# A change to a kernel

A Trainium2 kernel in raw Bass. Each change is traced through the code before it is run; then its result is given, and at the end why.

## The inputs

From the reference program:

~~~python
kernel_name = 'mk_gnn_resnorm_d4_gnn_r8_e485f1'
~~~

The reference program's inputs, by name, type and shape:

~~~text
x: float32 [12500, 128]
src: int32 [212500]
dst: int32 [212500]
edge_attr_128: float32 [212500, 128]
edge_weight: float32 [212500]
L0_gnn_W_self: float32 [128, 128]
L0_gnn_b_self: float32 [128]
L0_gnn_W_neigh: float32 [128, 128]
L0_gnn_b_neigh: float32 [128]
L0_gnn_scale: float32 [256]
L0_gnn_offset: float32 [256]
L1_gnn_W1_0: float32 [128, 32]
L1_gnn_b1_0: float32 [32]
L1_gnn_g1_0: float32 [32]
L1_gnn_be1_0: float32 [32]
L1_gnn_W2_0: float32 [32, 128]
L1_gnn_b2_0: float32 [128]
L1_gnn_g2_0: float32 [128]
L1_gnn_be2_0: float32 [128]
L1_gnn_W1_1: float32 [128, 32]
L1_gnn_b1_1: float32 [32]
L1_gnn_g1_1: float32 [32]
L1_gnn_be1_1: float32 [32]
L1_gnn_W2_1: float32 [32, 128]
L1_gnn_b2_1: float32 [128]
L1_gnn_g2_1: float32 [128]
L1_gnn_be2_1: float32 [128]
L2_gnn_W: float32 [384, 128]
L2_gnn_b: float32 [128]
L2_gnn_gamma: float32 [128]
L2_gnn_beta: float32 [128]
L3_gnn_kernel: float32 [128, 128]
L3_gnn_kernel_attention: float32 [256, 1]
~~~

## The kernel

This version passes the check below. Parts that the changes do not touch are left out, as marked.

~~~python
from contextlib import ExitStack
import numpy as np
import concourse.bass as bass
from concourse import mybir
ALU = mybir.AluOpType
ACT = mybir.ActivationFunctionType
F32 = mybir.dt.float32
BF16 = mybir.dt.bfloat16
F16 = mybir.dt.float16
I32 = mybir.dt.int32
U16 = mybir.dt.uint16
ONLY_DVE = (mybir.EngineType.DVE,)
ONLY_PE = (mybir.EngineType.PE,)
P = 128
BANK = 512
class RankSems:
    def __init__(self, sem, row_in):
        self.hi, self.given, self.plain = sem("rank_hi"), sem("rank_given"), sem("rank_plain")
        self.made, self.rows, self.stored = sem("rank_made"), sem("rank_rows"), sem("rank_stored")
# ... lines 20 to 34 left out
        self.done, self.stored = sem("self_done"), sem("self_stored")
# ... lines 36 to 41 left out
class SumSems:
    def __init__(self, sem, lo, own):
        self.lo = lo
        self.oht, self.smm, self.staged, self.hot = sem("z_oht"), sem("z_smm"), sem("z_staged"), sem("z_hot")
        self.pst, self.oh, self.mm, self.acc = own["pst"], own["oh"], own["mm"], own["acc"]
        self.own, self.ownc = sem("z_own"), [sem("z_ownc0"), sem("z_ownc1")]
class PassSems:
    def __init__(self, nth, first, own, got, got0):
# ... lines 50 to 55 left out
        self.acc = own["acc"]
# ... lines 57 to 88 left out
        self.done, self.half, self.batched = nth * steps, nth * (steps // 2) * 16, nth * batches
        self.add, self.var, self.std, self.rdy, self.ch = own["add"], own["var"], own["std"], own["rdy"], own["ch"]
# ... lines 91 to 98 left out
        self.sums = sem("gin_sums")
# ... lines 100 to 110 left out
def wait(eng, sem, value):
    if not isinstance(value, int) or value > 0:
        eng.wait_ge(sem, value)
class Chain:
    def __init__(self, eng, sem):
        self.eng, self.sem, self.base, self.n = eng, sem, 0, 0
# ... lines 117 to 121 left out
    def sync(self):
        wait(self.eng, self.sem, self.base + self.n)
# ... lines 124 to 126 left out
def gnn_program(nc, t, out):
    x, src, dst = t["x"], t["src"], t["dst"]
    edge_attr, edge_weight = t["edge_attr_128"], t["edge_weight"]
    N, D = x.shape
    E = src.shape[0]
    H = t["L1_gnn_W1_0"].shape[1]
    NB = -(-N // P)
# ... lines 134 to 140 left out
    G = 4
    RING = 8
    BODY = G * RING
    TILES = -(-((E + NB * (P - 1)) // P) // BODY) * BODY
    GROUPS = TILES // G
# ... lines 146 to 149 left out
    HROW = D + 2
    ACCW = 132
# ... lines 152 to 185 left out
    with ctx:
# ... lines 187 to 227 left out
        acc = big[:, 0:NB * ACCW]
        side = big[:, NB * ACCW:2 * NB * ACCW]
        p_all = side[:, 0:NP]
        z_all = side[:, 0:NB * H]
        y_all = acc[:, 0:NP]
        acc_t = acc[:, 0:SPANS * SPAN]
# ... lines 234 to 275 left out
        ps = ctx.enter_context(nc.psum_tensor("ps", [P, 8, BANK], F32))
# ... lines 277 to 299 left out
        earlier = take((CG * P,), BF16)
# ... lines 301 to 305 left out
        take = carver(acc, 0)
# ... lines 307 to 315 left out
        junk_x = acc[:, NP:NP + P // 2 + SG * LOOK // 2].bitcast(BF16)
        x_all = acc[:, 0:NP].rearrange("p (b f) -> p b f", f=D)
# ... lines 318 to 375 left out
        rows = take((RING * G * HROW,))
        pst = take((RING, G, FA))
        onehot = take((4, G, P))
# ... lines 379 to 410 left out
        acc_b = acc[:, 0:NP].rearrange("p (b f) -> p b f", f=D)
        x3 = side[:, 0:NP].rearrange("p (b f) -> p b f", f=D)
        sums4 = acc.rearrange("p (b f) -> p b f", f=ACCW)
# ... lines 414 to 435 left out
        ranks = RankSems(sem, lo_in)
        order = ScatterSems(sem)
        own = SelfSems(sem)
        pairs = PairSems(sem)
        s_pay = [sem(f"s_pay{k}") for k in range(3)]
        got = [sem(f"got{h}") for h in range(RING)]
        attr_in_sems = [sem(f"attr_in{h}") for h in range(4)]
        simple = {k: sem(f"sum_{k}") for k in ("zero", "pst", "oh", "mm", "acc")}
        names = ("pst", "oh", "mm", "acc", "oht")
        KEY_ROWS = [16 * len(range(k, SGROUPS + 1, 4)) for k in range(4)]
        per_pass = ITERS * G * 16
        per_lo = GROUPS // 4 * 16
        per_sum = QUADS // 4 * 16
        p0 = PassSems(0, 0, simple, got, 0)
        sums = SumSems(sem, lo_in, simple)
        p3 = MlpSems({"zero": simple["zero"]} | {k: sem(f"p3_{k}") for k in names + ("tr", "trc", "hmm", "var", "std", "hch", "hid", "msg")},
                     got, [per_pass] * RING, lo_in, [n + 2 * per_sum for n in KEY_ROWS], attr_in_sems)
        p4 = AttentionSems({"zero": simple["zero"]} | {k: sem(f"p4_{k}") for k in names + ("smm", "sc", "exp")},
                           got, [2 * per_pass] * RING, lo_in, [n + 2 * per_sum + per_lo for n in KEY_ROWS])
        n0 = FirstNodeSems(sem)
        BATCH = [(0, 1)] + [(s, s + 2) for s in range(1, NSTEPS - 1, 2)] + [(NSTEPS - 1, NSTEPS)]
        BATCH_OF = [b for b, (first, last) in enumerate(BATCH) for s in range(first, last)]
        SHARE = {2: [2] * NSTEPS, 3: [3] * NSTEPS, 4: [0] * (NSTEPS - 1) + [4]}
        X1_IN = [(NSTEPS - k + 2) // 3 * 16 for k in range(3)]
        nodes = {k: sem(f"node_{k}") for k in ("add", "var", "std", "rdy", "ch", "nrm", "xnew", "st", "tab0", "tab1",
                                               "ptr", "ptrc", "pmm", "pev", "tr")}
        n2, n3, n4 = (NodeSems(nodes, nth, NSTEPS, len(BATCH)) for nth in range(3))
        gin = GinSems(sem)
        edges_a_v = edges_a.rearrange("(t p) f -> p t f", p=P)
        attr_v = edge_attr[0:EC * P, :].rearrange("(p t) f -> p t f", p=P)
        PAY = (0, 64, 448, TILES)
        ATTR_TOTAL = SGROUPS // 2 * 16 * SG
        FILLED = 16 * ((TILES - COLS) // FILL_A)
        TAIL = SGROUPS
        PREP_AT, BIAS_AT, OWN_AT, OWN_GAP, FOLD_AT = 26, 30, 40, 8, 154
        assert OWN_AT + OWN_GAP * (NSTEPS - 1) < FOLD_AT - 2
        LIST_AT, CMP_AT = 50, 74
        ACT_HOT, LATE = 2, 3
        BATCHES = QB // 4
        assert BATCHES * 4 == QB and BATCHES + 6 <= NSTEPS + 2
        def look_bank(q):
            return ps[:, (2, 3, 6, 7)[q % 4], :]
        def unread(q, j):
            w = (j % CG + 1) * P
            if j < CG - 1:
                at = (0, P, 3 * P, 6 * P)[j]
                return asked[:, q % 2, at:at + w]
            region, at = {4: (junk_w, 0), 9: (junk_w, 5 * P), 6: (junk_w, 10 * P), 8: (junk_s, 0), 7: (junk_s, 4 * P), 5: (junk_x, 0)}[j]
            return region[:, at:at + w]
        def columns_in(l, k, u):
            return u * 2 + (GROUPS + l * (QUADS // 4 + 1) + k // 4 + 1)
        def hots_of_act(l, k, u):
            return u * (4 * ACT_HOT) + (l * (QUADS // 4) + k // 4) * (2 * ACT_HOT) + 2 * (k % 4) + 2
        def turn_bank(i):
            return bank_slot((i - 3) % 2)[:, 2 * BANK:3 * BANK]
        def got_rows(b):
            return got_side[:, b, :] if b < SIDE_B else got_work[:, b - SIDE_B, :]
        def blocks_of(table, s):
            return table[bass.ds(s * (BSTEP * P), BSTEP * P), :].rearrange("(b p) f -> p b f", p=P)
        def laps(eng, first, last, step):
            with eng.Fori(first, last) as i:
                for k in range(RING):
                    step(i * RING + k, k, i)
        def run_steps(eng, steps, unroll, lag, step):
            first = max(1, -(-lag // unroll))
            for s in range(first * unroll):
                step(s, s % unroll, s // unroll)
            with eng.Fori(first, steps // unroll) as i:
                for k in range(unroll):
                    step(i * unroll + k, k, i)
            for s in range(steps, steps + lag):
                step(s, s % unroll, s // unroll)
# ... lines 508 to 522 stand in the diff
            return (k - lag) % unroll, u + (k - lag) // unroll
        def load_blocks(eng_type, blk, g, tiles=G):
            _, v = nc.values_load_multi_w_load_instructions(
                blk[0:1, bass.ds(g * tiles, tiles)], eng_type, min_val=0, max_val=NB - 1,
                skip_runtime_bounds_check_because="each tile belongs to one of the NB blocks")
            return v
        def hidden_bank(k):
            return ps[:, (2, 3, 6, 7)[k % 4], :]
        y_bank = ps[:, 4:6, :].rearrange("p a b -> p (a b)")[:, 0:BSTEP * D]
        turned_bank = ps[:, 6:8, :].rearrange("p a b -> p (a b)")[:, 0:BSTEP * D]
        def bank_slot(k):
            return ps[:, 4 * k:4 * k + 4, :].rearrange("p a b -> p (a b)")
        block = ctx.enter_context(nc.Block())
        weight_loads = [
            (raw[:, 0, :], t["L0_gnn_W_self"]), (raw[:, 1, :], t["L0_gnn_W_neigh"]),
            (raw[:, 2, :], t["L3_gnn_kernel"]), (kaug[:, 0:D], t["L3_gnn_kernel"]),
            (ka[:, 0:1], t["L3_gnn_kernel_attention"][0:P, :]), (ka[:, 1:2], t["L3_gnn_kernel_attention"][P:2 * P, :]),
            (raw_bias[:, 0:D], t["L0_gnn_b_self"].partition_broadcast(P)),
            (raw_bias[:, D:2 * D], t["L0_gnn_b_neigh"].partition_broadcast(P)),
            (scale0[:, :], t["L0_gnn_scale"].partition_broadcast(P)),
            (raw_offs, t["L0_gnn_offset"].partition_broadcast(P)),
            (wc[:, :, :], t["L2_gnn_W"].rearrange("(k p) f -> p k f", p=P)),
            (b2c[:, :], t["L2_gnn_b"].partition_broadcast(P)),
            (gamma2[:, :], t["L2_gnn_gamma"].partition_broadcast(P)),
            (beta2[:, :], t["L2_gnn_beta"].partition_broadcast(P)),
        ]
        for l in range(2):
            weight_loads += [(w1[l][:, :], t[f"L1_gnn_W1_{l}"]), (w2[l][:, :], t[f"L1_gnn_W2_{l}"])]
            for c, v in enumerate(("b1", "g1", "be1")):
                weight_loads.append((col_h[l][:, c:c + 1], t[f"L1_gnn_{v}_{l}"].rearrange("(f o) -> f o", o=1)))
            for c, v in enumerate(("b2", "g2", "be2")):
                weight_loads.append((col_d[l][:, c:c + 1], t[f"L1_gnn_{v}_{l}"].rearrange("(f o) -> f o", o=1)))
        PREP = 9
        WIN = 16 * len(weight_loads)
        def x1_in(sp):
            for s in range(NSTEPS):
                wait(sp, n2.add, s - 2)
                sp.dma_start(xin[:, s % 3], blocks_of(x1_tab, s)).then_inc(n0.xl[s % 3], 16)
                if s >= 5:
                    table_out(sp, n2, s - 5)
            for s in range(NSTEPS - 5, NSTEPS):
                table_out(sp, n2, s)
        def table_out(sp, n, s):
            if n is n2:
                tab, row = q_tab, tabrow[:, s % 2, 0:BSTEP * D].rearrange("p (b f) -> p b f", f=D)
            else:
                tab, row = h_tab, tabrow[:, s % 2].rearrange("p (b f) -> p b f", f=HROW)
            sp.wait_ge(n.pev, n.done + s + 1)
            sp.dma_start(blocks_of(tab, s), row).then_inc(n.tab[s % 2], 16)
        def result_out(sp):
            for s in range(NSTEPS):
                sp.wait_ge(n4.nrm, n4.done + s + 1)
                row, at = s * BSTEP * P, s * BSTEP
                if s < NSTEPS - 1:
                    sp.dma_start(blocks_of(out, s), x3[:, at:at + BSTEP, :]).then_inc(n4.st, 16)
                else:
                    sp.wait_ge(n4.xnew, 2 * NSTEPS + 1)
                    full, part = N // P - at, N % P
                    sp.dma_start(out[row:row + full * P, :].rearrange("(b p) f -> p b f", p=P), x3[:, at:at + full, :]).then_inc(n4.st, 16)
                    sp.dma_start(out[row + full * P:N, :], x3[0:part, at + full, :]).then_inc(n4.st, 16)
        @block.sync
        def _(sp):
            sp.wait_ge(s_init, 1)
            for view, arr, there in ((key_i[0], src, s_srcin), (key_i[1], dst, s_dstin), (wt, edge_weight, s_keyin)):
                sp.dma_start(view[:, 0:EC], arr[0:EC * P].rearrange("(p t) -> p t", p=P)).then_inc(there, 16)
                sp.dma_start(view[0:ETAIL, EC:COLS],
                             arr[EC * P:E].rearrange("(p o) -> p o", o=1)).then_inc(there, 16)
            for dst_ap, src_ap in weight_loads:
                sp.dma_start(dst_ap, src_ap).then_inc(s_win, 16)
            sp.wait_ge(s_const, FILL)
            for c in range(COLS, TILES, FILL_A):
                sp.dma_start(edges_a_v[:, c:c + FILL_A, :], fill_a).then_inc(s_fill, 16)
            sp.wait_ge(ranks.stored, 32)
# ... lines 596 to 614 left out
            sp.wait_ge(p0.acc, TILES)
# ... lines 616 to 628 left out
            def edge_in(p, attrs):
                def step(s, k, u):
                    if attrs:
                        wait(sp, p.tr, s - 3)
                        sp.dma_start(attr[:, k % 4], edges_a_v[:, bass.ds(s * G, G), 0:D]).then_inc(p.attr[k % 4], 16)
                    wait(sp, p.oht, s - 3)
                    sp.dma_start(lo_bc[:, k % 4, :], lo_rows[bass.ds(s * (G * P), G * P)].partition_broadcast(P)).then_inc(p.lo[k % 4], 16)
                run_steps(sp, GROUPS, RING, 0, step)
            def pair_in(l):
                def step(s, k, u):
                    wait(sp, sums.oht, s + (l * QUADS - 3))
                    sp.dma_start(pair_bc[:, k % 4, :], pair_lo[bass.ds(s * (4 * P), 4 * P)].partition_broadcast(P)).then_inc(sums.lo[k % 4], 16)
                run_steps(sp, QUADS, RING, 0, step)
# ... lines 642 to 653 left out
            sp.wait_ge(sums.acc, TILES + 2 * PAIR_GROUPS)
# ... lines 655 to 665 left out
        def _(pool):
# ... lines 667 to 742 left out
            gathers(p0, x, D, pay_a_i, p0.mm, 0, rows)
# ... lines 744 to 754 left out
            gathers(p3, q_tab, D, pay_a_i, p3.hmm, 0, rows)
            pool.wait_ge(p3.acc, TILES)
            pool.memset(tabrow, 1.0).then_inc(p4.zero, 1)
            for s in range(NSTEPS):
                pool.wait_ge(n3.nrm, n3.done + s + 1)
                pool.wait_ge(n3.xnew, n3.done + s + 1)
                pool.memset(acc[:, s * BSTEP * D:(s + 1) * BSTEP * D if s < NSTEPS - 1 else NB * ACCW], 0.0).then_inc(p4.zero, 1)
            for k in range(2):
                pool.wait_ge(n3.tab[k], n3.half + NSTEPS // 2 * 16)
            gathers(p4, h_tab, HROW, pay_a_i, p4.mm, 0, rows)
        @block.scalar
        def _(act):
# ... lines 767 to 774 left out
            for n in range(2):
# ... lines 776 to 778 left out
                act.activation(to[:, 0:full, :], of[:, 0:full, :], ACT.Copy).then_inc(o.rows, 1)
                act.activation(to[0:part, full, :], of[0:part, full, :], ACT.Copy).then_inc(o.rows, 1)
            act.wait_ge(o.rows, 4)
# ... lines 782 to 869 left out
            def message_out(l):
                def columns(first, k):
                    act.activation(pair_at[:, k * 4:k * 4 + 16], pair_dst[:, bass.ds(first * 4, 16)], ACT.Copy).then_inc(sums.pst, 1)
                def step(s, k, u):
                    act.wait_ge(sums.smm, s + (l * QUADS + 1))
                    wait(act, sums.mm, s + (GROUPS + l * QUADS - 3))
                    act.activation(pair_msg[:, k % 4, :], ps[:, k % 4, 0:4 * H3], ACT.Copy).then_inc(sums.staged, 1)
                    if k % 4 == 2:
                        wait(act, sums.oh, s + (GROUPS + l * QUADS - 2))
                        columns(s + 2, (k + 2) % RING)
                    if k % 4 < ACT_HOT:
                        hot = pair_hot[:, k % 4, 3, :]
                        done = hots_of_act(l, k, u)
                        if k % 4 == 0:
                            act.wait_ge(sums.pst, columns_in(l, k, u))
                        act.activation(hot, iota_s[:, :], ACT.Abs, scale=-1.0, bias=pair_at[:, k * 4 + 3:k * 4 + 4]).then_inc(sums.hot, 1)
                        act.wait_ge(sums.hot, done - 1)
                        act.activation(hot, hot, ACT.Relu, scale=-1.0, bias=pair_one).then_inc(sums.hot, 1)
# ... lines 888 to 891 left out
                run_steps(act, QUADS, RING, 0, step)
# ... lines 893 to 946 left out
            def gin_act(l):
# ... lines 948 to 964 left out
                if l == 0:
# ... lines 966 to 968 left out
                    run_steps(act, NSTEPS, 2, 0, zout)
# ... lines 970 to 996 left out
            run_steps(act, GROUPS, RING, 4, mlp)
# ... lines 998 to 1003 left out
            run_steps(act, GROUPS, RING, 0, expo)
            last_act()
        @block.tensor
        def _(pe):
# ... lines 1008 to 1017 left out
            for m_ in range(HBATCHES):
                pe.wait_ge(o.hot, m_ + 1)
                if m_ == 0:
                    pe.wait_ge(o.rows, 4)
# ... lines 1022 to 1086 left out
            def sum_step(s, k, u):
                g, (kk, gu) = s - 1, back(k, u, 1, RING)
                if live(g, GROUPS):
                    pe.wait_ge(p0.oh, g + 1)
                    pe.wait_ge(got[kk], gu * (16 * G) + 16 * G)
                    wait(pe, p0.acc, (g - 3) * G)
                    for j in range(G):
                        at = (kk * G + j) * D
                        m = pe.matmul(ps[:, kk % 4, j * D:(j + 1) * D], lhsT=onehot[:, kk % 4, j], rhs=rows[:, at:at + D], start=True, stop=True)
# ... lines 1096 to 1108 left out
            laps(pe, 1, 6, sum_step)
# ... lines 1110 to 1141 left out
            laps(pe, NEXT // RING, GROUPS // RING, sum_step)
            group(GROUPS)
            pe.wait_ge(p0.acc, TILES)
            for i in range(-1, NSTEPS + 2):
                s, g = i + 1, i - 2
                if s < NSTEPS:
                    front = bank_slot(s % 2)
                    wait(pe, n0.relu, s - 1)
                    for j in range(BSTEP):
                        at = (s * BSTEP + j) * D
                        m = pe.transpose(front[:, j * D:(j + 1) * D], acc[:, at:at + D], ident[:, :])
# ... lines 1153 to 1192 left out
            def pair_sums(l):
                def step(s, k, u):
                    g, (kk, gu) = s - LATE, back(k, u, LATE, RING)
                    if live(s, QUADS):
                        bl = load_blocks(ONLY_PE, blk_row, s)
                        pe.wait_ge(sums.oht, s + (l * QUADS + 1))
                    if live(g, QUADS):
                        if not live(s, QUADS):
                            pe.wait_ge(sums.oh, g + (GROUPS + l * QUADS + 1))
                        if kk % 4 < ACT_HOT:
                            pe.wait_ge(sums.hot, hots_of_act(l, kk, gu))
                        else:
                            pe.wait_ge(sums.staged, g + (l * QUADS + 1))
                        if kk % QUADS_G == 0:
                            wait(pe, sums.acc, gu * 2 + (kk // QUADS_G + TILES + l * PAIR_GROUPS - 1))
                    for j in range(4):
                        if live(s, QUADS):
                            m = pe.matmul(ps[:, k % 4, j * H3:(j + 1) * H3], lhsT=pair_turn[:, k % 4, j * P:(j + 1) * P], rhs=z3_flat[:, bass.ds(bl[j] * H3, H3)], start=True, stop=True)
                            if j == 3:
                                m.then_inc(sums.smm, 1)
                        if live(g, QUADS):
                            m = pe.matmul(ps[0:H3, 4 + kk // QUADS_G, :], lhsT=pair_msg[:, kk % 4, j * H3:(j + 1) * H3], rhs=pair_hot[:, kk % 4, j, :],
                                          start=kk % QUADS_G == 0 and j == 0, stop=kk % QUADS_G == QUADS_G - 1 and j == 3)
                            if j == 3:
                                m.then_inc(sums.mm, 1)
                run_steps(pe, QUADS, RING, LATE, step)
# ... lines 1219 to 1258 left out
                        pe.wait_ge(n.ptrc, n.done + g + 1)
                        res = bank_slot(g % 2)
                        for j in range(BSTEP):
                            m = pe.matmul(res[:, j * 2 * D:j * 2 * D + HROW], lhsT=proj_t[:, g % 2, j * D:(j + 1) * D], rhs=kaug[:, :], start=True, stop=True)
                        m.then_inc(n.pmm, 1)
            def gin_pe(l):
                g = gin
                pe.wait_ge(sums.acc, TILES + (l + 1) * PAIR_GROUPS)
                for c in range(PCH):
                    for h in range(4):
                        at = h * PART + c * PW
                        m = pe.matmul(ps[:, c, 0:PW], lhsT=fold3[0:H3, h, :], rhs=acc_t[0:H3, at:at + PW], start=h == 0, stop=h == 3)
                    m.then_inc(g.tr, 1)
                pe.wait_ge(g.sums, l + 1)
                pe.matmul(ps[:, 7, 0:2], lhsT=fold[:, :], rhs=gin_cols[:, 0:2], start=True, stop=True).then_inc(g.fold, 1)
                pe.wait_ge(g.aff, 2 * l + 1)
                pe.matmul(ps[:, 7, 8:9], lhsT=w2r[l][0:H, :], rhs=gin_cols[0:H, 8:9], start=True, stop=True).then_inc(g.fold, 1)
                for i, (c, h) in enumerate(WIDE):
                    if (c, h) == (1, 0):
                        pe.wait_ge(g.hbn, l + 1)
                    if c >= 2:
                        pe.wait_ge(g.ev, l * len(WIDE) + (c - 2) * 4 + h + 1)
                    pe.matmul(ps[:, 4 * (c % 2) + h, 0:PW], lhsT=w2s[h * H:(h + 1) * H, :], rhs=h4[h * H:(h + 1) * H, c * PW:(c + 1) * PW], start=True, stop=True).then_inc(g.mm, 1)
                if l == 0:
                    def narrow(s, k, u):
                        pe.wait_ge(g.act, min(5, -(-(s + 1) * BSTEP * P // (N // 5))))
                        wait(pe, g.zev, s - 1)
                        for j in range(BSTEP):
                            m = pe.matmul(bank_slot(k)[:, j * H:(j + 1) * H], lhsT=y_all[:, bass.ds(s * (BSTEP * P) + j * P, P)], rhs=w1[1][:, :], start=True, stop=True)
                        m.then_inc(g.zmm, 1)
                    write_out(NSTEPS, 2, 0, narrow)
                    pe.wait_ge(g.zev, NSTEPS)
            for l in range(2):
                own_columns(l)
                pair_sums(l)
                gin_pe(l)
            pe.wait_ge(own.bias, 3)
            second_pe()
            pe.wait_ge(n2.pev, n2.done + NSTEPS)
            p = p3
            def mlp(s, k, u):
                if live(s, GROUPS):
                    pe.wait_ge(p.attr[k % 4], u * 32 + (k // 4 * 16 + 16))
                    wait(pe, p.trc, s - 1)
                    for j in range(G):
                        m = pe.transpose(ps[:, k % 2, j * P:(j + 1) * P], attr[:, k % 4, j], ident[:, :])
                    m.then_inc(p.tr, 1)
                g, (kk, gu) = s - 1, back(k, u, 1, RING)
                if live(g, GROUPS):
                    bl = load_blocks(ONLY_PE, blk_a, g)
                    pe.wait_ge(p.trc, g + 1)
                    pe.wait_ge(p.oht, g + 1)
                    pe.wait_ge(p.got[kk], gu * (16 * G) + (p.got0[kk] + 16 * G))
                    wait(pe, p.std, g - 3)
                    wait(pe, p.hid, g - 3)
                    for j in range(G):
                        o = hidden_bank(kk)[:, j * P:(j + 1) * P]
                        at = (kk * G + j) * D
                        pe.matmul(o, lhsT=attr_t[:, kk % 2, j * P:(j + 1) * P], rhs=wc[:, 2, :], start=True, stop=False)
                        pe.matmul(o, lhsT=ident[:, :], rhs=rows[:, at:at + D], start=False, stop=False)
                        m = pe.matmul(o, lhsT=onehot_t[:, kk % 2, j * P:(j + 1) * P], rhs=p_all[:, bass.ds(bl[j] * D, D)], start=False, stop=True)
                    m.then_inc(p.hmm, 1)
                g, kk = s - 5, (k - 5) % RING
                if live(g, GROUPS):
                    pe.wait_ge(p.oh, g + 1)
                    pe.wait_ge(p.msg, g + 1)
                    wait(pe, p.acc, g * G - G)
                    for j in range(G):
                        m = pe.matmul(ps[:, 4 + kk % 2, j * P:(j + 1) * P], lhsT=onehot[:, kk % 4, j], rhs=msg[:, kk % 2, j], start=True, stop=True)
                    m.then_inc(p.mm, 1)
            run_steps(pe, GROUPS, RING, 5, mlp)
            pe.wait_ge(p3.acc, TILES)
            third_pe()
# ... lines 1332 to 1338 stand in the diff
                    pe.wait_ge(q.oht, g + 1)
                    wait(pe, q.sc, g * 4 - 7)
# ... lines 1341 to 1356 stand in the diff
            ch = Chain(dve, s_sort)
            ch.post(dve.tensor_copy(tile_h, tile_no))
            ch.post(dve.memset(small[:, :], 0.0))
            ch.post(dve.memset(cells[:, :], 0.0))
            dve.wait_ge(s_srcin, 32)
            o = ranks
            dve.tensor_scalar(hi_i, key_i[0], 7, None, ALU.arith_shift_right).then_inc(o.hi, 1)
            dve.wait_ge(s_dstin, 32)
            dve.tensor_scalar(span_i, key_i[1], SPAN_BITS, None, ALU.arith_shift_right).then_inc(o.hi, 1)
            dve.wait_ge(o.hi, 2)
            ch.post(dve.tensor_scalar(lo_a, key_i[0], P - 1, None, ALU.bitwise_and))
            dve.wait_ge(o.plain, 3)
            ch(dve.tensor_scalar(span_f, span_i, float(-CENTRE), None, ALU.add))
            dve.scalar_tensor_tensor(out=cell_f, in0=hi_i, scalar=float(SPANS), in1=span_f, op0=ALU.mult, op1=ALU.add).then_inc(o.given, 1)
            dve.wait_ge(s_const, KEY_TAB)
            for m in range(HBATCHES):
                at, w = m * HB, min(HB, COLS - m * HB)
                wait(dve, o.hist, m - 2)
                b, rest = divmod(w, HQ)
                for keys, first, last in ((hi_h, 0, NB), (span_h, NB, KEYS)):
                    n = last - first
                    ins = dve.tensor_tensor(hot[m % 3][:, 0:b, first:last, :], keys[:, at:at + b * HQ].rearrange("p (b c) -> p b c", c=HQ).unsqueeze(2).to_broadcast([P, b, n, HQ]),
                                            key_tab[:, first:last, :].unsqueeze(1).to_broadcast([P, b, n, HQ]), ALU.is_equal)
                    if rest:
                        ins = dve.tensor_tensor(hot[m % 3][:, b, first:last, 0:rest], keys[:, at + b * HQ:at + w].unsqueeze(1).to_broadcast([P, n, rest]),
                                                key_tab[:, first:last, 0:rest], ALU.is_equal)
                ins.then_inc(o.hot, 1)
            dve.wait_ge(o.hist, HBATCHES)
            dve.wait_ge(o.cnt, -(-HBATCHES // 2))
            ch.post(dve.memset(starts_a[0:NB, 0:1], 0.0))
            ch(dve.tensor_tensor_scan(starts_a[0:NB, 1:SPANS * CGROUPS + 1], counts_flat[0:NB, :], counts_flat[0:NB, :], 0.0, ALU.add, ALU.max))
            total = starts_a[0:NB, SPANS * CGROUPS:SPANS * CGROUPS + 1]
            ch(dve.tensor_scalar(small_i[0:NB, 0:1], total, float(P - 1), None, ALU.add))
            ch(dve.tensor_scalar(small_i[0:NB, 1:2], small_i[0:NB, 0:1], 7, None, ALU.arith_shift_right))
            dve.tensor_copy(small[0:NB, 2:3], small_i[0:NB, 1:2]).then_inc(o.given, 1)
            dve.wait_ge(o.made, 3)
            ch.post(dve.tensor_copy(small[:, 3:4], ps[:, 7, 0:1]))
            ch(dve.tensor_scalar(small[:, 4:5], ps[:, 7, 0:1], float(P), None, ALU.mult))
            dve.tensor_scalar(cmp_a[0:NB, :], tile_h[0:NB, :], small[0:NB, 3:4], None, ALU.is_ge).then_inc(o.given, 1)
            ch.post(dve.tensor_scalar(cells[0:NB, 0:SPANS], first_a[0:NB, :, 0], small[0:NB, 4:5], None, ALU.add))
            ch.post(dve.tensor_scalar(cells[0:NB, SPANS:SPANS + 1], total, small[0:NB, 4:5], None, ALU.add))
            ch(dve.tensor_tensor(small[:, 5:6], small[:, 2:3], small[:, 3:4], ALU.add))
            ch(dve.tensor_scalar(small[:, 5:6], small[:, 5:6], -1.0, 0.0, ALU.add, ALU.max))
            for q in range(4):
                ins = dve.tensor_scalar(fill_pos[:, q:q + 1], small[:, 5:6], 4.0, float(q), ALU.mult, ALU.add)
            ins.then_inc(o.ranked, 1)
            dve.wait_ge(o.made, 4)
            ch(dve.tensor_scalar(blk_a[0:1, :].rearrange("p (c t) -> p c t", c=4), ps[0:1, 0:4, 0:TILES // 4], -1.0, None, ALU.add))
            dve.wait_ge(s_const, EARLIER)
            def ask(q):
                dve.wait_ge(o.row_in[q % 4], q // 4 * 16 + 16)
                wait(dve, o.asked, q)
                n = min(SG, COLS - q * SG)
                for g in range(-(-n // CG)):
                    k, first = q % 2 * 2 + g, first_a[0:NB, :, q * (SG // CG) + g]
                    ch.post(dve.tensor_scalar(quarter[0:NB, g, :], first, small[0:NB, 4:5], 0.25, ALU.add, ALU.mult))
                dve.tensor_scalar(asked[:, q % 2, 0:n * P].rearrange("p (j e) -> p j e", e=P), row_bc[:, q % 4, 0:n, P:2 * P], iota_p[:, 0:1], None, ALU.is_equal)
                ch.sync()
                for g in range(-(-n // CG)):
                    ch.post(dve.tensor_copy(split_a[0:NB, q % 2 * 2 + g, 0:SPANS], quarter[0:NB, g, :]))
                ch.sync()
                for g in range(-(-n // CG)):
                    at = split_a[0:NB, q % 2 * 2 + g, :]
                    ins = dve.tensor_tensor(at[:, SPANS:LOOK], quarter[0:NB, g, :], at[:, 0:SPANS], ALU.subtract)
                ins.then_inc(o.asked, 1)
            def place(q):
                n = min(SG, COLS - q * SG)
                dve.wait_ge(o.look, q + 1)
                for j in range(n):
                    c, jj = q * SG + j, j % CG
                    w = (jj + 1) * P
                    dve.scalar_tensor_tensor(out=unread(q, j).rearrange("p (j e) -> p j e", e=P), in0=row_bc[:, q % 4, j - jj:j + 1, 0:P], scalar=cell_f[:, c:c + 1],
# ... lines 1429 to 1540 left out
            dve.memset(acc[:, 0:NP], 0.0).then_inc(p0.zero, 1)
            dve.wait_ge(p0.zero, 1)
            AHEAD = 2
            def stage_edges(p, s, k):
                dve.tensor_copy(pst[:, k], pay_a[:, bass.ds(s * G, G), :]).then_inc(p.pst, 1)
            def weighted_onehot(p, k, j, scale):
                ins = dve.tensor_scalar(onehot[:, k % 4, j], iota[:, :], pst[:, k, j, 0:1], scale, ALU.is_equal, ALU.mult)
                if j == G - 1:
                    ins.then_inc(p.oh, 1)
            def add_tile(p, bl, g, j, pitch, width, tile_sums):
                wait(dve, p.acc, g * G + (p.first * G + j))
                o = acc[:, bass.ds(bl[j] * pitch, width)]
                dve.tensor_tensor(o, o, tile_sums, ALU.add).then_inc(p.acc, 1)
            def sum_step(s, k, u):
# ... lines 1555 to 1560 left out
                if live(g, GROUPS):
                    bl = load_blocks(ONLY_DVE, blk_a, g)
                    dve.wait_ge(p0.mm, g + 1)
                    for j in range(G):
                        add_tile(p0, bl, g, j, D, D, ps[:, kk, j * D:(j + 1) * D])
# ... lines 1566 to 1631 left out
            laps(dve, 1, PAY[1] // (G * RING), sum_step)
            dve.wait_ge(s_pay[1], 16)
            laps(dve, PAY[1] // (G * RING), 6, sum_step)
# ... lines 1635 to 1653 left out
            laps(dve, NEXT // RING, GROUPS // RING, sum_step)
            for s in range(GROUPS, GROUPS + 3):
                group(s)
            dve.wait_ge(p0.acc, TILES)
# ... lines 1658 to 1776 left out
            def pair_sums(l):
                def step(s, k, u):
                    q, (kq, uq) = s - 1, back(k, u, 1, RING)
                    g, (kg, ug) = s - 8, back(k, u, 8, RING)
                    flush = kg % QUADS_G == 0 and live(g, QUADS)
                    if flush:
                        group = ug * 2 + kg // QUADS_G
                        v = load_span(group)
                    if live(s, QUADS):
                        dve.wait_ge(sums.lo[k % 4], u * 32 + (KEY_ROWS[k % 4] + l * per_sum + k // 4 * 16 + 16))
                        wait(dve, sums.smm, s + (l * QUADS - 3))
                        dve.tensor_scalar(pair_turn[:, k % 4, :], pair_bc[:, k % 4, :], iota_p[:, 0:1], None, ALU.is_equal).then_inc(sums.oht, 1)
                    if live(q, QUADS):
                        if kq % 4 == 0:
                            dve.wait_ge(sums.pst, columns_in(l, kq, uq))
                        wait(dve, sums.mm, q + (GROUPS + l * QUADS - 3))
                        for j in range(3 if kq % 4 < ACT_HOT else 4):
                            ins = dve.tensor_scalar(pair_hot[:, kq % 4, j, :], iota_s[:, :], pair_at[:, kq * 4 + j:kq * 4 + j + 1], None, ALU.is_equal)
                        ins.then_inc(sums.oh, 1)
                    if flush:
                        dve.wait_ge(sums.mm, g + (GROUPS + l * QUADS + QUADS_G))
                        wait(dve, sums.acc, group + (TILES + l * PAIR_GROUPS))
                        at = acc_t[0:H3, bass.ds(v * SPAN, SPAN)]
                        dve.tensor_tensor(at, at, ps[0:H3, 4 + kg // QUADS_G, :], ALU.add).then_inc(sums.acc, 1)
                run_steps(dve, QUADS, RING, 8, step)
                dve.wait_ge(sums.acc, TILES + (l + 1) * PAIR_GROUPS)
# ... lines 1803 to 1841 left out
                dve.tensor_tensor(col[9], ps[:, 7, 8:9], col_d[l][:, 0:1], ALU.add).then_inc(g.hbn, 1)
                def wide_of(n):
                    nodes = (n * CH, (n + 1) * CH - 1)
                    return max(i for i, (q, h) in enumerate(WIDE) if h * PART + q * PW <= nodes[1] and h * PART + (q + 1) * PW > nodes[0])
                for n in sorted(range(NCH), key=wide_of):
                    dve.wait_ge(g.ev, l * len(WIDE) + wide_of(n) + 1)
                    ins = dve.bn_stats(bn_part[:, n, :], y_all[:, n * CH:(n + 1) * CH])
                c(ins)
                affine(bn_part.rearrange("p n f -> p (n f)"), 2, bn_cols, col_d[l][:, 1:2], col_d[l][:, 2:3])
                for n in range(5):
                    part = y_all[:, n * (N // 5):(n + 1) * (N // 5)]
                    dve.wait_ge(g.ybn, 5 * l + n + 1)
                    dve.scalar_tensor_tensor(out=part, in0=part, scalar=0.01, in1=part, op0=ALU.mult, op1=ALU.max).then_inc(g.act, 1)
            for l in range(2):
                own_columns(l)
                pair_sums(l)
                gin_dve(l)
            node_dve(n2, 2)
            p = p3
            dve.wait_ge(n2.pev, n2.done + NSTEPS)
            for k in range(2):
                dve.wait_ge(n2.tab[k], n2.half + NSTEPS // 2 * 16)
            def mlp(s, k, u):
                turn, (kt, ut) = s - AHEAD, back(k, u, AHEAD, RING)
                g, kk = s - (AHEAD + 3), (k - (AHEAD + 3)) % RING
                done, kd = s - (AHEAD + 6), (k - (AHEAD + 6)) % 2
                if live(done, GROUPS):
                    bl = load_blocks(ONLY_DVE, blk_a, done)
                def add(j):
                    if live(done, GROUPS):
                        add_tile(p, bl, done, j, D, D, ps[:, 4 + kd, j * P:(j + 1) * P])
                std = spread[:, kk % 4, 1, :]
                def shift(j):
                    v = hid[:, kk % 2, j]
                    return dve.scalar_tensor_tensor(out=v, in0=beta2[:, :], scalar=std[:, j:j + 1], in1=v, op0=ALU.mult, op1=ALU.add)
                if live(s, GROUPS):
                    stage_edges(p, s, k)
                if live(turn, GROUPS):
                    wait(dve, p.hmm, turn - 1)
                    turned_onehot(p, kt, ut, onehot_t[:, kt % 2])
                if live(done, GROUPS):
                    dve.wait_ge(p.mm, done + 1)
                add(0)
                if live(g, GROUPS):
                    dve.wait_ge(p.std, g + 1)
                    wait(dve, p.msg, g - 1)
                    dve.reciprocal(spread[:, kk % 4, 2, :], std).then_inc(p.hch, 1)
                    dve.tensor_tensor(hid[:, kk % 2], hidden_bank(kk).rearrange("p (j f) -> p j f", f=D),
                                      gamma2[:, :].unsqueeze(1).to_broadcast([P, G, D]), ALU.mult).then_inc(p.hch, 1)
                add(1)
                if live(g, GROUPS):
                    for j in range(G):
                        ins = dve.tensor_scalar(onehot[:, kk % 4, j], iota[:, :], pst[:, kk, j, 0:1], None, ALU.is_equal)
                    ins.then_inc(p.oh, 1)
                add(2)
                if live(g, GROUPS):
                    dve.wait_ge(p.hch, g * 2 + 2)
                    shift(0)
                    shift(1)
                add(3)
                if live(g, GROUPS):
                    shift(2)
                    shift(3).then_inc(p.hid, 1)
            run_steps(dve, GROUPS, RING, AHEAD + 6, mlp)
            dve.wait_ge(p.acc, TILES)
            node_dve(n3, 3)
            q = p4
            dve.wait_ge(n3.pev, n3.done + NSTEPS)
            for k in range(2):
                dve.wait_ge(n3.tab[k], n3.half + NSTEPS // 2 * 16)
            ch(dve.tensor_copy(a3[:, :, 0], a_all[:, :]))
            ch(dve.tensor_tensor(a_all[:, :], a_all[:, :], a3[:, :, 0], ALU.subtract))
# ... lines 1914 to 1923 stand in the diff
                    stage_edges(q, turn, kt)
                    wait(dve, q.smm, turn - 3)
                    turned_onehot(q, kt, ut, turned_h[:, kt % 4])
                if live(g, GROUPS):
                    sc = [score[:, kk % 2, f, :] for f in range(4)]
                    parts = ps[:, 6 + kk % 2, 0:3 * G].rearrange("p (j c) -> p j c", c=3)
                    other = rows[:, kk * G * HROW:(kk + 1) * G * HROW].rearrange("p (j f) -> p j f", f=HROW)[:, :, D + 1]
                    dve.wait_ge(q.smm, g + 1)
                    dve.tensor_reduce(sc[0], parts, mybir.AxisListType.X, ALU.add).then_inc(q.sc, 1)
                    dve.wait_ge(q.got[kk], gu * (16 * G) + (q.got0[kk] + 16 * G))
                    dve.wait_ge(q.sc, g * 4 + 1)
                    dve.tensor_tensor(sc[0], sc[0], other, ALU.add).then_inc(q.sc, 1)
                    dve.wait_ge(q.sc, g * 4 + 2)
                    dve.scalar_tensor_tensor(out=sc[1], in0=sc[0], scalar=0.2, in1=sc[0], op0=ALU.mult, op1=ALU.max).then_inc(q.sc, 1)
                    dve.wait_ge(q.sc, g * 4 + 3)
                    wait(dve, q.exp, g - 1)
                    dve.tensor_scalar(sc[2], sc[1], -2.0, 2.0, ALU.max, ALU.min).then_inc(q.sc, 1)
                g, (kk3, _) = s - (AHEAD + 5), back(k, u, AHEAD + 5, RING)
                if live(g, GROUPS):
                    dve.wait_ge(q.exp, g + 1)
                if live(done, GROUPS):
# ... lines 1945 to 1954 stand in the diff
        "L0_gnn_W_self", "L0_gnn_b_self", "L0_gnn_W_neigh", "L0_gnn_b_neigh", "L0_gnn_scale", "L0_gnn_offset",
        "L1_gnn_W1_0", "L1_gnn_b1_0", "L1_gnn_g1_0", "L1_gnn_be1_0", "L1_gnn_W2_0", "L1_gnn_b2_0", "L1_gnn_g2_0", "L1_gnn_be2_0",
        "L1_gnn_W1_1", "L1_gnn_b1_1", "L1_gnn_g1_1", "L1_gnn_be1_1", "L1_gnn_W2_1", "L1_gnn_b2_1", "L1_gnn_g2_1", "L1_gnn_be2_1",
        "L2_gnn_W", "L2_gnn_b", "L2_gnn_gamma", "L2_gnn_beta", "L3_gnn_kernel", "L3_gnn_kernel_attention"]
def kernel(**inputs):
    import numpy as _np
    import concourse.bacc as _bacc
    from concourse import mybir as _mybir
    from concourse.bass_utils import run_bass_kernel_spmd as _run
    nc = _bacc.Bacc("TRN2", target_bir_lowering=False, num_devices=1)
    arrays, args = {}, {}
    for name in _INS:
        a = _np.ascontiguousarray(inputs[name])
        arrays[f"in_{name}_dram"] = a
        args[name] = nc.dram_tensor(f"in_{name}_dram", a.shape, _mybir.dt.from_np(a.dtype), kind="ExternalInput").ap()
    out = nc.dram_tensor("out_0_dram", inputs["x"].shape, _mybir.dt.float32, kind="ExternalOutput").ap()
    gnn_program(nc, args, out)
    r = _run(nc, [arrays], core_ids=[0])
    return r.results[0]["out_0_dram"]
~~~

## The check

Each version is built for the chip and then run in the instruction-level simulator with its race detector on. The run must end, and the outputs must be finite and agree with the reference within bounds. A version can fail by a data race, a semaphore race, a deadlock, NaN or inf, wrong values, a read of memory that it has not written, or a refusal by the build. The simulator fills memory that was never written with NaN and refuses most reads of bytes that still belong to an earlier tile. The race detector takes semaphore waits and drains, with what follows from them, as order. Queue order serves between TensorE's matmuls and transposes, except in the row-tile case below; on another engine it does not order a compute instruction's write after an earlier compute instruction's read, whatever the distance. It also counts as data races, when nothing orders them, two engines on one PSUM bank and 32-partition quadrant, reads included; two matmuls from different row tiles of one tiling mode into one bank and quadrant; and two Pool instructions in which different Q7 cores both read or both write the same 16 partitions, the cores being counted from each operand's start partition. A wait on an engine's compute instruction covers its earlier compute instructions. Most reads of SBUF or PSUM bytes last written under another tensor's name are refused, padding included.

## Change 1, to the kernel above

~~~diff
--- before.py
+++ after.py
@@ -508,15 +508,9 @@
         def write_out(steps, unroll, lag, step):
             for s in range(steps + lag):
                 step(s, s % unroll, s // unroll)
-        def run_thirds(eng, lag, step):
-            laps = GROUPS // (3 * RING)
-            for s in range(3 * RING):
-                step(s, s % RING, s // RING, s % 3)
-            with eng.Fori(1, laps) as i:
-                for k in range(3 * RING):
-                    step(i * (3 * RING) + k, k % RING, i * 3 + k // RING, k % 3)
-            for s in range(laps * 3 * RING, GROUPS + lag):
-                step(s, s % RING, s // RING, s % 3)
+        def weighted_sums(k, j):
+            t = k % 4 * G + j
+            return ps[:, t // 3, t % 3 * (D + 1):(t % 3 + 1) * (D + 1)]
         def live(s, n):
             return not isinstance(s, int) or 0 <= s < n
         def back(k, u, lag, unroll):
@@ -1332,7 +1326,7 @@
             pe.wait_ge(n3.pev, n3.done + NSTEPS)
             q = p4
             pe.wait_ge(q.zero, NSTEPS + 3)
-            def attend(s, k, u, third):
+            def attend(s, k, u):
                 g, (kk, gu) = s - 1, back(k, u, 1, RING)
                 if live(g, GROUPS):
                     bl = load_blocks(ONLY_PE, blk_a, g)
@@ -1341,16 +1335,16 @@
                     for j in range(G):
                         m = pe.matmul(ps[:, 6 + kk % 2, 3 * j:3 * j + 3], lhsT=turned_h[:, kk % 4, j * P:(j + 1) * P], rhs=a3_flat[:, bass.ds(bl[j] * 3, 3)], start=True, stop=True)
                     m.then_inc(q.smm, 1)
-                g, (kk, gu), sums = s - 4, back(k, u, 4, RING), 2 * ((third - 4) % 3)
+                g, (kk, gu) = s - 4, back(k, u, 4, RING)
                 if live(g, GROUPS):
                     pe.wait_ge(q.oh, g + 1)
                     pe.wait_ge(q.got[kk], gu * (16 * G) + (q.got0[kk] + 16 * G))
-                    wait(pe, q.acc, g * G - 2 * G)
+                    wait(pe, q.acc, g * G - 3 * G)
                     for j in range(G):
                         at = (kk * G + j) * HROW
-                        m = pe.matmul(ps[:, sums + j // 2, (j % 2) * 256:(j % 2) * 256 + D + 1], lhsT=onehot[:, kk % 4, j], rhs=rows[:, at:at + D + 1], start=True, stop=True)
+                        m = pe.matmul(weighted_sums(kk, j), lhsT=onehot[:, kk % 4, j], rhs=rows[:, at:at + D + 1], start=True, stop=True)
                     m.then_inc(q.mm, 1)
-            run_thirds(pe, 4, attend)
+            run_steps(pe, GROUPS, RING, 4, attend)
         @block.vector
         def _(dve):
             dve.wait_ge(s_const, TILE_NO)
@@ -1914,10 +1908,10 @@
             ch(dve.tensor_copy(a3[:, :, 1], a_all[:, :]))
             dve.tensor_tensor(a3[:, :, 2], a_all[:, :], a3[:, :, 1], ALU.subtract).then_inc(q.zero, 1)
             dve.wait_ge(q.zero, NSTEPS + 3)
-            def attend(s, k, u, third):
+            def attend(s, k, u):
                 turn, (kt, ut) = s - AHEAD, back(k, u, AHEAD, RING)
                 g, (kk, gu) = s - (AHEAD + 4), back(k, u, AHEAD + 4, RING)
-                done, sums = s - (AHEAD + 8), 2 * ((third - (AHEAD + 8)) % 3)
+                done, kd = s - (AHEAD + 8), (k - (AHEAD + 8)) % RING
                 if live(done, GROUPS):
                     bl = load_blocks(ONLY_DVE, blk_a, done)
                 if live(turn, GROUPS):
@@ -1945,10 +1939,10 @@
                     dve.wait_ge(q.mm, done + 1)
                 for j in range(G):
                     if live(done, GROUPS):
-                        add_tile(q, bl, done, j, ACCW, D + 1, ps[:, sums + j // 2, (j % 2) * 256:(j % 2) * 256 + D + 1])
+                        add_tile(q, bl, done, j, ACCW, D + 1, weighted_sums(kd, j))
                     if live(g, GROUPS):
                         weighted_onehot(q, kk3, j, score[:, kk3 % 2, 3, j:j + 1])
-            run_thirds(dve, AHEAD + 8, attend)
+            run_steps(dve, GROUPS, RING, AHEAD + 8, attend)
             dve.wait_ge(q.acc, TILES)
             node_dve(n4, 4)
 _INS = ["x", "src", "dst", "edge_attr_128", "edge_weight",
~~~

### Trace

1. Diff, in order.
 - Helpers: `run_thirds` goes. `weighted_sums(k, j)` arrives and maps tile `t = k % 4 * G + j` to PSUM bank `t // 3`, columns `t % 3 * (D + 1)` onward.
 - PE `attend`: loses `third`.
 - PE weighted sums: `sums` goes, the output becomes `weighted_sums(kk, j)`, and the wait on `q.acc` goes from `g * G - 2 * G` to `g * G - 3 * G`.
 - PE driver: `run_steps(pe, GROUPS, RING, 4, attend)`.
 - DVE `attend`: `kd = (k - 10) % RING` replaces `sums`, since `AHEAD` is 2.
 - DVE adds: they read `weighted_sums(kd, j)`.
 - DVE driver: `run_steps(dve, GROUPS, RING, AHEAD + 8, attend)`.

2. Shapes and legality. `x3` and `ident` usage give D = 128, so a tile is 129 fp32 columns. Three tiles take 3 x 129 = 387 of 512 columns, so no output crosses a bank. The largest t is 15, which is bank 5, columns 0 to 128. The scores sit in banks 6 and 7 (`ps[:, 6 + kk % 2, ...]`), which the new map does not reach. The output is fp32 from TensorE, read by VectorE as the only PSUM input of an add. Both are legal.

3. Does the shared bank disturb accumulation? Each matmul has `start=True, stop=True`. The Trainium skill's PSUM page says that a first matmul clears the bank's written bits but not its data, and nothing here adds onto an earlier partial sum. Values of neighbours in a bank survive, so this closes.

4. Loop drivers.
 - PE: lag 4 gives `first = max(1, 1) = 1`. Static steps are 0..7, the loop starts at s = 8, and the tail is GROUPS..GROUPS+3. In the loop g = s - 4 is at least 4, so the symbolic `live` returning true is right.
 - DVE: lag 10 gives `first = 2`. Static steps are 0..15, the loop starts at 16 and done is at least 6. The tail runs s = GROUPS..GROUPS+9, whose last done is GROUPS - 1. `TILES` is a multiple of BODY = 32, so GROUPS is a multiple of 8 and `steps // unroll` is exact.
 - Index agreement: at DVE s = 10, k = 2, `kd = (2 - 10) % 8 = 0` for done = 0. At s = 18, k = 2, kd = 0 for done = 8. PE group 8 at s = 12 has k = 4, `kk = 0`. Both sides name the same tiles.

5. Slot reuse for the same bytes. Groups g and g - 4 share slots. PE group 4 waits for `q.acc` at 4 * 4 - 12 = 4 above nothing, counted relative to the wait's base: the form `g * G - 3 * G` asks that groups 0..g-4 are added. For g = 4 that is the four adds of group 0. `add_tile` increments once per tile, and its wait `g * G + (p.first * G + j)` shows the same count. So no bytes are overwritten before they are read.

6. Banks by group, by hand:
 - k % 4 = 0: t = 0..3, banks 0, 0, 0, 1.
 - k % 4 = 1: t = 4..7, banks 1, 1, 2, 2.
 - k % 4 = 2: t = 8..11, banks 2, 3, 3, 3.
 - k % 4 = 3: t = 12..15, banks 4, 4, 4, 5.
 Group 0's tile 3 and group 1's tiles 0 and 1 are in bank 1. Group 1's tiles 2 and 3 and group 2's tile 0 are in bank 2. All outputs cover 128 partitions, hence all four quadrants. The old map gave each of three consecutive groups its own pair of banks.

7. Question: is the DVE read of group 0's tile 3 (bank 1) ordered with the PE write of group 1's tile 0 (bank 1)? First the direction where the read comes first. PE group 1 runs in PE step 5. Its waits are `pe.wait_ge(q.oh, 2)`, the `got` of slot 1, and `wait(pe, q.acc, 4 - 12)`, which is -8 and is dropped. `q.oh` reaches 2 in DVE step s with s - 7 = 1, which is s = 8. The adds of group 0 are in DVE step 10. So nothing holds PE group 1 until the add has read bank 1.

8. The other direction: does the add of group 0 wait for PE group 1 to have finished? DVE step 10 has these waits, besides those on DVE's own `q.sc` and `q.acc`, on `q.lo` and on an earlier `q.exp`:
 - `dve.wait_ge(q.mm, done + 1)`, which is 1: group 0's matmuls only.
 - `dve.wait_ge(q.smm, g + 1)` with g = 4, which is 5. The score matmuls of group 4 come in PE step 5, before that step's weighted matmuls of group 1. A wait on a PE instruction covers earlier ones, and group 1's are later.
 - `wait(dve, q.smm, turn - 3)` with turn = 8, also 5.
 - `dve.wait_ge(q.exp, g + 1)` with g = 3, which is 4. The body of `expo` is left out, but its scores come from DVE's `q.sc`. The printed lines tie nothing there to group 1's `q.mm`.
 - `q.got` concerns gathers into slot 4 of `rows`, whose buffer wait is on groups of an earlier lap at most.
 None covers group 1's weighted matmuls.

9. A middle trip, done = 8: the DVE step is 18, with waits mm >= 9 and smm >= 13. Group 12's score matmuls come in PE step 13, whose later part is weighted group 9. Group 9 writes bank 1 at tiles 0 and 1 after `q.oh` >= 10 and after the acc of groups 0..5. DVE reads group 8's tile 3 in bank 1. It is again unordered both ways. For done = 9 the same holds in bank 2 against group 10. The last pair in a lap of four, groups 3 and 4, uses banks 4, 5 against 0, 1 and is clean. Group 10 may also run beside adds of group 8.

10. The consequence. The Trainium skill's PSUM page says TensorE writing while VectorE reads one bank in the same quadrant is a collision even at disjoint columns, with no arbitration. The race check counts it too. Tile columns being disjoint (258..386 against earlier ones) is therefore no defence.

11. Other places, briefly. `onehot[:, kk3 % 4]` for group s - 7 reuses the slot of group s - 11, and `q.mm` >= s - 9 covers groups up to s - 10, so that is closed. Deadlock: PE's acc wait is looser than before and DVE's waits are unchanged, so no cycle is added. Entry: PE waits on `q.zero` for a total that needs DVE's increment after `node_dve(n3, 3)`, so earlier DVE PSUM reads are behind it.

12. Weighing: values, indices and bounds hold. The fault is that adjacent groups share banks 1 and 2 while the waits keep only equal slots apart. It holds from group 0 against group 1 and recurs on every lap. The forecast is a data race by PSUM bank conflict.

Verdict before the run: it fails with a data race (chance of passing: 4 in 100).

### Result

The version failed with a data race.

~~~text
PsumBankConflict: PSUM bank conflict (core 0): DVE READ(ps) and the earlier PE WRITE(ps) both use PSUM bank 1, partitions 0-31, and nothing orders them: the earlier instruction is PE instruction #34570 and engine DVE is only synchronized with PE instructions through #34568.
Prior Instruction I-37922 :  PE Matmult out=[dt.float32@ps_set+770:[[4096, 128], [1, 129]]] in=[dt.float32@work_set+650:[[14720, 128], [1, 129]], dt.float32@work_set+4896:[[14720, 128], [1, 128]]] start_tensor_calc=True stop_tensor_calc=True tile_size=(128, 128) tile_position=(0, 0) 
Current Instruction I-54971 : DVE TensorTensor out=[dt.float32@big_set:R[DVE_tmp_54976][[25872, 128], [1, 129]]] in=[dt.float32@big_set:R[DVE_tmp_54976][[25872, 128], [1, 129]], dt.float32@ps_set+512:[[4096, 128], [1, 129]]] op=AluOpType.add  update:S[p4_acc]++1
~~~

## Trying a fix

Steps 7 and 8 found it: `ps_set+512` is group 0's tile 3, read by DVE; `ps_set+770` is group 1's tile 1, written by PE #34570, while DVE is synchronized only through #34568. Groups sharing a bank need their writes and reads of it ordered; the fix here puts complete writes before reads, and complete reads before reuse.

~~~diff
--- before.py
+++ after.py
@@ -510,5 +510,5 @@
                 step(s, s % unroll, s // unroll)
         def weighted_sums(k, j):
-            t = k % 4 * G + j
+            t = k % 4 // 2 * 9 + k % 2 * G + j
             return ps[:, t // 3, t % 3 * (D + 1):(t % 3 + 1) * (D + 1)]
         def live(s, n):
@@ -1340,5 +1340,5 @@
                     pe.wait_ge(q.oh, g + 1)
                     pe.wait_ge(q.got[kk], gu * (16 * G) + (q.got0[kk] + 16 * G))
-                    wait(pe, q.acc, g * G - 3 * G)
+                    wait(pe, q.acc, g * G - (2 + kk % 2) * G)
                     for j in range(G):
                         at = (kk * G + j) * HROW
@@ -1937,5 +1937,5 @@
                     dve.wait_ge(q.exp, g + 1)
                 if live(done, GROUPS):
-                    dve.wait_ge(q.mm, done + 1)
+                    dve.wait_ge(q.mm, done + (2 - kd % 2))
                 for j in range(G):
                     if live(done, GROUPS):
~~~

Pairs of groups now own banks 0-2 or 3-5, with a largest t of 16. DVE reads a pair after both groups' matmuls; PE rewrites it after both groups' adds. The new risk is deadlock, but group `done + 1` needs only one-hots and adds from earlier DVE steps. `GROUPS` is even, so the last wait stays attainable. Left-out gather waits are the small remaining doubt. Chance of passing: 92 in 100.

The patched version passed the check.

The pass bears out the cause; the patched version was not run on a chip. It cures the fault, though no hunk was tested alone. It gives up some overlap: even groups' adds wait for the next group's matmuls. The stricter `q.acc` wait adds no order: DVE issues the adds of group g - 3 before the increment that takes `q.oh` to g + 1, so the wait on `q.oh` already covers them. The forecast's "needs only one-hots and adds" is too narrow: the PE also waits for `q.got`, `q.oht` and `q.sc`. The gather waits rested on left-out lines.

## Why change 1 failed

The deciding rule is the Trainium skill's PSUM page and the check's: TensorE write and VectorE read of one bank and quadrant collide even at disjoint columns. Before the change, each group had a pair of banks that came round every third group, and `g * G - 2 * G` waited for its last adds. On trn2, if they overlap in time, the error is raised and colliding reads mostly return wrong data.

The trace in hindsight. Step 6's bank table, with steps 7 and 8 showing both directions unordered, decided it; those steps hold. Step 12 is wrong that the waits keep only equal slots apart: `pe.wait_ge(q.oh, g + 1)` also puts the adds of group g - 3 before group g's matmuls. That does not reach adjacent groups, so the verdict is unchanged.

Step 8 rested partly on left-out lines, the body of `expo` and the gathers behind `q.got`. The message settles that doubt: nothing hidden there covered the write. The trace named no second fault, and the patched version's run showed none.

To carry over. When PSUM outputs are packed more tightly, list the banks of every pair of groups that the waits let run together, and check that the wait distance separates groups by shared bank, not only by shared columns.
